# A change to a kernel

A Trainium2 kernel in Tile for eight cores. Each change is traced through the code before it is run; then its result is given, and at the end why.

## The inputs

From the reference program:

~~~python
kernel_name = 'mk_adaln_ffn_d2_seqx_r4_01d0be'
~~~

The reference program's inputs, by name, type and shape, before any split over the cores:

~~~text
x: bfloat16 [16, 256, 256]
cond_1024: bfloat16 [16, 256]
L0_cond_W: bfloat16 [256, 512]
L0_cond_b: bfloat16 [256]
L0_cond_alpha: bfloat16 [256]
L0_ffn_gate_w: bfloat16 [256, 8]
L0_ffn_gate_b: bfloat16 [8]
L0_ffn_w1: bfloat16 [8, 256, 1024]
L0_ffn_b1: bfloat16 [8, 1024]
L0_ffn_w2: bfloat16 [8, 1024, 256]
L0_ffn_b2: bfloat16 [8, 256]
L1_cond_router_w: bfloat16 [8, 256]
L1_cond_router_t_w: bfloat16 [8, 256]
L1_cond_router_bias: bfloat16 [8]
L1_cond_sw1: bfloat16 [512, 256]
L1_cond_sw3: bfloat16 [512, 256]
L1_cond_sw2: bfloat16 [256, 512]
L1_cond_rw1: bfloat16 [8, 128, 256]
L1_cond_rw2: bfloat16 [8, 256, 128]
L1_ffn_w1: bfloat16 [1024, 256]
L1_ffn_b1: bfloat16 [1024]
L1_ffn_w2: bfloat16 [256, 1024]
L1_ffn_b2: bfloat16 [256]
~~~

## The kernel

This version passes the check below. Parts that the changes do not touch are left out, as marked.

~~~python
import concourse.bass as bass
import concourse.tile as tile
from concourse import mybir
from concourse.masks import make_identity
from concourse.libnrt import PhysicalAddress, get_dma_mask_from_physical, logical_to_physical_core_id
BF = mybir.dt.bfloat16
F16 = mybir.dt.float16
F32 = mybir.dt.float32
U32 = mybir.dt.uint32
A = mybir.AluOpType
AF = mybir.ActivationFunctionType
AX = mybir.AxisListType
ET = mybir.EngineType
GROUP = [list(range(8))]
MAGIC = 12582912.0
D = 256
T = 256
NEWTON = 5
def input_shard_spec():
    s = ("core_a", "core_b", "hbm")
    return {"x": (s, None, None), "cond_1024": (s, None)}
def kernel(tc, ins, outs):
    nc = tc.nc
    with tc.sbuf_pool(name="const", bufs=1) as cp:
        K(tc, ins, outs[0], cp).run()
class K:
    def __init__(self, tc, ins, out, cp):
        self.tc, self.nc, self.ins, self.out = tc, tc.nc, ins, out
        self.cp = cp
        nc = tc.nc
        self.V, self.S, self.G, self.PE = nc.vector, nc.scalar, nc.gpsimd, nc.tensor
    def bank(self, shape, dt=F32, name="pt"):
        return self.ps.tile(shape, dt, name=name, tag="b", bufs=self.nb)
    def c(self, shape, dt, name):
        return self.cp.tile(shape, dt, name=name)
    def t(self, shape, dt, name):
        return self.tp.tile(shape, dt, name=name)
    def tc_tile(self, shape, dt, name):
        return self.tp.tile(shape, dt, name=name, bufs=1)
    def run(self):
        with self.tc.sbuf_pool(name="mw", bufs=1) as self.mw:
            self.load()
            self.nb = 2
            with self.tc.psum_pool(name="psh", bufs=1, reuse_waits="tile") as self.ps:
                self.head()
            with self.tc.psum_pool(name="psr", bufs=1, reuse_waits="tile") as self.prt:
                self.route_tiles()
                with self.tc.psum_pool(name="ps0", bufs=1, reuse_waits="tile") as self.ps, self.tc.sbuf_pool(name="rnnp", bufs=1) as self.tp:
                    self.rnn()
                self.nb = 6
                with self.tc.sbuf_pool(name="fall", bufs=1, reuse_waits="tile") as self.tp, self.tc.psum_pool(name="psf", bufs=1, reuse_waits="tile") as self.ps:
                    self.route0()
            with self.tc.sbuf_pool(name="moep", bufs=2, reuse_waits="tile") as self.tp, self.tc.psum_pool(name="ps1", bufs=1, reuse_waits="tile") as self.ps:
                with self.tc.manual_schedule(engines={ET.PE, ET.Activation, ET.DVE, ET.Pool, ET.SP}):
                    self.moe()
        with self.tc.sbuf_pool(name="late", bufs=1, reuse_waits="tile") as self.cp, self.tc.sbuf_pool(name="latet", bufs=3, reuse_waits="tile") as self.tp:
            self.land = self.c([128, 4, 8, D], BF, "land")
            self.pid = self.nc.partition_id()
            self.nb = 4
            with self.tc.psum_pool(name="ps2", bufs=1, reuse_waits="tile") as self.ps:
                with self.tc.manual_schedule(engines={ET.PE, ET.Activation, ET.DVE}):
                    self.cond1()
                    self.quant_x()
                    self.ffn1()
                self.store()
    def load(self):
        nc, ins, c = self.nc, self.ins, self.c
        sy, ac = nc.sync, nc.scalar
        mw = lambda shape, name: self.mw.tile(shape, BF, name=name)
        self.vec0 = c([128, 8], BF, "vec0")
        self.vec = c([90, 128], BF, "vec")
        flat = lambda nm: (ins[nm][:, :].flatten() if len(ins[nm].shape) == 2 else ins[nm][:]).rearrange("(n p) -> n p", p=128)
        col = lambda nm: (ins[nm][:, :].flatten() if len(ins[nm].shape) == 2 else ins[nm][:]).rearrange("(n p) -> p n", p=128)
        with nc.allow_non_contiguous_dma("a few hundred elements, one per partition"):
            sy.dma_start(self.vec0[:, 0:2], col("L0_cond_b"))
            self.brow = c([1, D], BF, "brow")
            ac.dma_start(self.brow[:], ins["L0_cond_b"][None, :])
            ac.dma_start(self.vec0[:, 2:4], col("L0_cond_alpha"))
            ac.dma_start(self.vec0[:, 4:8], col("cond_1024"))
        self.xT = c([128, 2, 512], BF, "xT")
        self.WT = c([128, 4, D], BF, "WT")
        xf = ins["x"][:, :, :].flatten_outer_dims()
        sy.dma_start_transpose(self.WT[:, 2:4], ins["L0_cond_W"][:, D:2 * D])
        sy.dma_start_transpose(self.xT[:, :, 0:T], xf[0:T, :])
        sy.dma_start_transpose(self.xT[:, :, T:2 * T], xf[T:2 * T, :])
        sy.dma_start_transpose(self.WT[:, 0:2], ins["L0_cond_W"][:, 0:D])
        self.ident = c([128, 128], BF, "ident")
        make_identity(nc, self.ident[:])
        r0 = 0
        for nm, n in [("L1_ffn_b1", 8), ("L1_ffn_b2", 2), ("L0_ffn_b1", 64), ("L0_ffn_b2", 16)]:
            nc.gpsimd.dma_start(self.vec[r0:r0 + n, :], flat(nm))
            r0 += n
        self.gw = c([128, 2, 8], BF, "gw")
        sy.dma_start(self.gw[:], ins["L0_ffn_gate_w"][:, :].rearrange("(k p) e -> p k e", p=128))
        self.gb_bc = c([128, 8], BF, "gb_bc")
        sy.dma_start(self.gb_bc[:], ins["L0_ffn_gate_b"][None, :].to_broadcast([128, 8]))
        self.w1s = mw([128, 8, 2, 1024], "w1s")
        self.w2s = mw([128, 8, 8, D], "w2s")
        self.f1 = mw([128, 8, D], "f1")
        self.f2 = mw([128, 2, 1024], "f2")
        for e in range(8):
            if e == 2:
                sy.dma_start(self.f1[:], ins["L1_ffn_w1"][:, :].rearrange("(o p) i -> p o i", p=128))
                sy.dma_start(self.f2[:], ins["L1_ffn_w2"][:, :].rearrange("(o p) i -> p o i", p=128))
            sy.dma_start(self.w1s[:, e], ins["L0_ffn_w1"][e].rearrange("(k p) f -> p k f", p=128))
            sy.dma_start(self.w2s[:, e], ins["L0_ffn_w2"][e].rearrange("(k p) f -> p k f", p=128))
        self.s13T = c([128, 2, 8, 128], BF, "s13T")
        self.s2T = c([128, 4, 2, 128], BF, "s2T")
        self.r1T = c([128, 2, 8, 128], BF, "r1T")
        self.r2T = c([128, 8, 2, 128], BF, "r2T")
        self.f1T = c([128, 8, 2, 128], BF, "f1T")
        self.f2T = c([128, 2, 8, 128], F16, "f2T")
        self.rb_bc = c([128, 8], BF, "rb_bc")
        sy.dma_start(self.rb_bc[:], ins["L1_cond_router_bias"][None, :].to_broadcast([128, 8]))
        self.fb2_bc = c([128, D], BF, "fb2_bc")
        sy.dma_start(self.fb2_bc[:], ins["L1_ffn_b2"][None, :].to_broadcast([128, D]))
        self.rw_tok = c([8, 2, D], BF, "rw_tok")
        sy.dma_start(self.rw_tok[:, 0, :], ins["L1_cond_router_w"][:, :])
        sy.dma_start(self.rw_tok[:, 1, :], ins["L1_cond_router_t_w"][:, :])
        m2 = lambda ap: ap.rearrange("p k a b -> p k (a b)")
        sy.dma_start_transpose(m2(self.s13T[:, :, 0:4]), ins["L1_cond_sw1"][:, :])
        sy.dma_start_transpose(m2(self.s13T[:, :, 4:8]), ins["L1_cond_sw3"][:, :])
        sy.dma_start_transpose(m2(self.r1T[:]), ins["L1_cond_rw1"][:, :, :].flatten_outer_dims())
        sy.dma_start_transpose(m2(self.s2T[:]), ins["L1_cond_sw2"][:, :])
        sy.dma_start_transpose(self.r2T[:].rearrange("p a b c -> p (a b c)").unsqueeze(1), ins["L1_cond_rw2"][:, :, :].flatten_outer_dims())
    def head(self):
        c, V, S, G, PE, ident = self.c, self.V, self.S, self.G, self.PE, self.ident
        self.vecT = c([128, 98], F32, "vecT")
        act0 = c([128, 1], F32, "act0")
        V.memset(act0[:], 0.0)
        self.S.activation(act0[:], act0[:], AF.Sigmoid)
        self.wz = wz = c([128, 512], BF, "wz")
        V.memset(wz[:], 0.0)
        self.ones1 = c([1, T], BF, "ones1")
        V.memset(self.ones1[:], 1.0)
        pw = self.bank([128, 512], F32, "pw")
        for i in range(9):
            PE.matmul(pw[:], wz[:, 0:128], wz[:], start=True, stop=True)
        self.ident16 = c([128, 128], F16, "ident16")
        V.tensor_copy(self.ident16[:], ident[:])
        self.nid16 = c([128, 128], F16, "nid16")
        V.tensor_scalar(self.nid16[:], ident[:], -1.0, None, op0=A.mult)
        V.tensor_copy(self.vecT[:, 0:8], self.vec0[:])
        vecT = self.vecT
        self.b0 = vecT[:, 0:2]
        self.leak = c([128, 2], F32, "leak")
# ... lines 147 to 172 left out
        c, V, G, PE, ident = self.c, self.V, self.G, self.PE, self.ident
# ... lines 174 to 195 left out
    def gates(self, s, pg, P):
        PE = self.PE
        for k in range(2):
            ks = slice(k * 128, (k + 1) * 128)
            for j in range(2):
                PE.matmul(pg[:, k, :], self.WT[:, 2 + j, ks], self.xT[:, j, s * T:(s + 1) * T], start=j == 0, stop=P is None and j == 1)
            if P is not None:
                for j in range(2):
                    PE.matmul(pg[:, k, :], self.Wh16[:, j, ks], P[:, j, 1:1 + T], start=False, stop=j == 1)
    def rnn(self):
        V, S, G, PE, t = self.V, self.S, self.G, self.PE, self.t
# ... lines 207 to 209 left out
        LAST = 4
        un = []
        K2 = range(2)
        one = lambda nm: self.ps.tile([128, T], F32, name=nm, tag=nm, bufs=1)
        prs = [one(f"pr{k}") for k in K2]
        pres = [one(f"pe{k}") for k in K2]
        for s in range(2):
# ... lines 217 to 221 left out
            z["pg"] = [one(f"pg{k}") if s else self.prt.tile([128, 512], F32, name=f"pg0{k}", tag=("psr", "ptk")[k], bufs=1) for k in K2]
# ... lines 223 to 226 left out
        def xpart(s):
            z = un[s]
            for k in K2:
                PE.matmul(z["pg"][k][:, 0:T], self.brow[:, k * 128:(k + 1) * 128], self.ones1[:], start=True, stop=False, skip_group_check=True)
        def zpart(s, it=0):
            z = un[s]
            for k in K2:
                ks = slice(k * 128, (k + 1) * 128)
                for j in K2:
                    PE.matmul(z["pg"][k][:, 0:T], self.WT[:, 2 + j, ks], self.xT[:, j, s * T:(s + 1) * T], start=it == LAST and j == 0, stop=j == 1, skip_group_check=True)
        def hpart(s, it, js):
            z = un[s]
            src = z["H"] if it in (1, LAST) else z["d"]
            if it:
                for j in js:
                    for k in K2:
                        PE.matmul(z["pg"][k][:, 0:T], self.Wh16[:, j, k * 128:(k + 1) * 128], src[:, j, 1:1 + T], start=False, stop=j == 1, skip_group_check=True)
        def sig(s, it, k):
            z = un[s]
            S.activation(z["g"][:, k, :], z["pg"][k][:, 0:T], AF.Sigmoid, bias=self.b0[:, k:k + 1] if it == LAST else 0.0)
        def mulu(s, it, k):
            z = un[s]
            V.tensor_tensor(z["u"][:, k, :], z["g"][:, k, :], z["x"][:, k, :], A.mult)
            if it == 0:
                V.tensor_tensor(z["u"][:, k, 0:1], z["u"][:, k, 0:1], self.lc[:, s, k:k + 1], A.add)
        def pre(s, it, k):
            z = un[s]
            if not it:
                return
            P = z["H"][:, k, 1:1 + T]
            if it < 3:
                PE.matmul(z["pe"][k][:], self.dle[:, k, :], P, start=True, stop=False)
            else:
                PE.matmul(z["pe"][k][:], id16[:], P, start=True, stop=False)
                PE.matmul(z["pe"][k][:], self.dal[:, k, :], P, start=False, stop=False)
            PE.matmul(z["pe"][k][:], id16[:], z["u"][:, k, :], start=False, stop=True)
        def tanh(s, it, k):
            z = un[s]
            dst = z["HT"] if it == LAST else z["f"]
            S.activation(dst[:, k, :], z["pe"][k][:] if it else z["u"][:, k, :], AF.Tanh)
        def sq(s, it, k):
            z = un[s]
            if it < 3 and k:
                S.activation(z["q"][:, k, :], z["f"][:, k, :], AF.Square)
            elif it < 3:
                V.tensor_tensor(z["q"][:, k, :], z["f"][:, k, :], z["f"][:, k, :], A.mult)
        def mm(s, it):
            z = un[s]
            if it == 3:
                G.tensor_tensor(z["m"][:], z["J"][:], z["H"][:, :, 1:1 + T], A.mult)
        def rpart(s, it, k):
            z = un[s]
            if not it:
                return
            PE.matmul(z["pr"][k][:], nid16[:], z["m"][:, k, :] if it == 3 else z["H"][:, k, 2:2 + T], start=True, stop=False)
            PE.matmul(z["pr"][k][:], id16[:], (z["HT"] if it == LAST else z["f"])[:, k, :], start=False, stop=True)
        def jac(s, it, k):
            z = un[s]
            if it < 3:
                a, b = (self.kleak[:, 2 + k:3 + k], self.kleak[:, k:k + 1]) if it == 0 else (self.nleak[:, k:k + 1], self.leak[:, k:k + 1])
                (G if k and it else V).tensor_scalar(z["J"][:, k, :], z["q"][:, k, :], a, b, op0=A.mult, op1=A.add)
        def scan(s, it, k):
            z = un[s]
            if it == 0:
                V.tensor_tensor_scan(z["H"][:, k, 2:2 + T], z["J"][:, k, :], z["f"][:, k, :], 0.0, op0=A.mult, op1=A.add)
            elif it < 3:
                V.tensor_tensor_scan(z["d"][:, k, 2:2 + T], z["J"][:, k, :], z["pr"][k][:], 0.0, op0=A.mult, op1=A.add)
            else:
                V.tensor_tensor_scan(z["H"][:, k, 2:2 + T], z["J"][:, k, :], z["pr"][k][:], self.vecT[:, 4 + 2 * s + k:5 + 2 * s + k], op0=A.mult, op1=A.add)
        def add(s, it, k):
            z = un[s]
            if it in (1, 2):
                G.tensor_tensor(z["H"][:, k, 2:2 + T], z["H"][:, k, 2:2 + T], z["d"][:, k, 2:2 + T], A.add)
# ... lines 300 to 327 left out
        with self.tc.manual_schedule(engines={ET.PE, ET.Activation, ET.DVE, ET.Pool}):
# ... lines 329 to 349 left out
            self.psr = self.prt.tile([128, 512], F32, name="psr", tag="psr", bufs=1)
            f = (1, LAST)
            def tail_warm(n):
                for i in range(n):
                    PE.matmul(pres[i % 2][:], self.wz[:, 0:128], self.wz[:, 0:T], start=True, stop=True)
# ... lines 355 to 364 left out
                pre(*f, k)
            for k in K2:
                tanh(*f, k)
            rpart(*f, 0)
            self.route_logits(1)
            rpart(*f, 1)
            for k in K2:
                S.activation(un[1]["q"][:, k, :], un[1]["pr"][k][:], AF.Square, accum_out=self.res[:, 2 + k:3 + k])
            self.route_mask(0)
            self.route_tok(0)
            self.route_max(1)
            tail_warm(4)
            self.route_mask(1, True)
            self.route_counts()
            self.route_tok(1)
            tail_warm(8)
    def slow_rnn(self):
        V, S, G, PE, t, tc = self.V, self.S, self.G, self.PE, self.tc_tile, self.tc
        H = [t([128, 2, 258], F16, f"sH{s}") for s in range(2)]
        g, u, f, q, d = (t([128, 2, T], F16, f"s{n}") for n in "gufqd")
        J = t([128, 2, T], F16, "sJ")
        for s in range(2):
            V.memset(H[s][:], 0.0)
            V.tensor_copy(H[s][:, :, 1:2], self.c16[:, s, :].unsqueeze(2))
        def sweep(s, out):
            pg = self.bank([128, 2, T], F32, "spg")
            pre = self.bank([128, 2, T], F32, "spre")
            self.gates(s, pg, H[s])
            for k in range(2):
                S.activation(g[:, k, :], pg[:, k, :], AF.Sigmoid, bias=self.b0[:, k:k + 1])
            V.tensor_tensor(u[:], g[:], self.xc[:, :, s * T:(s + 1) * T], A.mult)
            for k in range(2):
                V.scalar_tensor_tensor(pre[:, k, :], H[s][:, k, 1:1 + T], self.leak[:, k:k + 1], u[:, k, :], op0=A.mult, op1=A.add)
            S.activation(out, pre[:], AF.Tanh)
        with tc.For_i(0, T):
            for s in range(2):
                sweep(s, f[:])
                V.tensor_tensor(q[:], f[:], f[:], A.mult)
                V.tensor_tensor(u[:], f[:], H[s][:, :, 2:2 + T], A.subtract)
                for k in range(2):
                    V.tensor_scalar(J[:, k, :], q[:, k, :], self.nleak[:, k:k + 1], self.leak[:, k:k + 1], op0=A.mult, op1=A.add)
                    V.tensor_tensor_scan(d[:, k, :], J[:, k, :], u[:, k, :], 0.0, op0=A.mult, op1=A.add)
                V.tensor_tensor(H[s][:, :, 2:2 + T], H[s][:, :, 2:2 + T], d[:], A.add)
                V.tensor_scalar(H[s][:, :, 2:2 + T], H[s][:, :, 2:2 + T], 1.0, -1.0, op0=A.min, op1=A.max)
        for s in range(2):
            sweep(s, self.HT[:, :, s * T:(s + 1) * T])
    def absmax(self, i):
        V = self.V
        if i == 0:
            c = self.c
            self.sw1 = c([128, 8], F32, "sw1")
            self.sw2 = c([128, 2], F32, "sw2")
            self.am2 = c([128, 2, 4], F32, "am2")
        if i < 4:
            V.tensor_reduce(self.sw1[:, i * 2:i * 2 + 2], self.f1[:, i * 2:i * 2 + 2], AX.X, A.max, apply_absolute_value=True)
        else:
            i -= 4
            V.tensor_reduce(self.am2[:, i // 2, (i % 2) * 2:(i % 2) * 2 + 2], self.f2[:, i // 2, (i % 2) * 512:(i % 2) * 512 + 512].rearrange("p (a b) -> p a b", a=2), AX.X, A.max, apply_absolute_value=True)
    def scales(self, w):
        V, c = self.V, self.c
        if w == 0:
            self.isw = c([128, 10], F32, "isw")
            sw, isw = self.sw1, self.isw[:, 0:8]
        else:
            V.tensor_reduce(self.sw2[:], self.am2[:], AX.X, A.max)
            sw, isw = self.sw2, self.isw[:, 8:10]
        V.tensor_scalar(sw[:], sw[:], 1e-8, 1.0 / 127.0, op0=A.max, op1=A.mult)
        V.reciprocal(isw, sw[:])
    def quantise(self, i):
        G, isw = self.G, self.isw
        if i == 0:
            self.q1 = self.mw.tile([128, 8, D], BF, name="q1")
            self.q2w = self.mw.tile([128, 2, 1024], F16, name="q2w")
        q1, q2w = self.q1, self.q2w
        qt = self.t([128, 512], F32, "qt")
        if i < 4:
            for j in range(2):
                o = i * 2 + j
                G.tensor_scalar(qt[:, j * D:(j + 1) * D], self.f1[:, o, :], isw[:, o:o + 1], MAGIC, op0=A.mult, op1=A.add)
            G.tensor_scalar(q1[:, i * 2:i * 2 + 2, :].rearrange("p a b -> p (a b)"), qt[:], -MAGIC, 1.0, op0=A.add, op1=A.mult)
        else:
            o = i - 4
            sl = (slice(None), o // 2, slice((o % 2) * 512, (o % 2) * 512 + 512))
            G.tensor_scalar(qt[:], self.f2[sl], isw[:, 8 + o // 2:9 + o // 2], MAGIC, op0=A.mult, op1=A.add)
            G.tensor_scalar(q2w[sl], qt[:], -MAGIC, 1.0, op0=A.add, op1=A.mult)
    def prep(self):
        c, S, G, PE, ident = self.c, self.S, self.G, self.PE, self.ident
        self.rwT = c([128, 2, 2, 8], BF, "rwT")
        pr = self.bank([128, 4, 8], BF)
        for j in range(2):
            for k in range(2):
                PE.transpose(pr[:, j * 2 + k, :], self.rw_tok[:, j, k * 128:(k + 1) * 128], ident[:8, :8])
        S.copy(self.rwT[:].rearrange("p j k e -> p (j k) e"), pr[:])
        self.condbc = c([128, 4, 128], BF, "condbc")
        G.tensor_copy(self.condbc[:], self.condb[:].rearrange("p s c -> p (s c)").unsqueeze(2).to_broadcast([128, 4, 128]))
    def diagonals(self):
        G, c = self.G, self.c
        self.dg = c([128, 2, 2, 128], F32, "dgs")
        for j in range(2):
            for k in range(2):
                src = self.isw[:, 8 + k:9 + k] if j else self.sw2[:, k:k + 1]
                G.tensor_scalar(self.dg[:, j, k, :], self.identf[:], src, 0.0, op0=A.mult, op1=A.add)
        self.b1s = c([128, 8], F32, "b1s")
        G.tensor_tensor(self.b1s[:], self.vecT[:, 8:16], self.isw[:, 0:8], A.mult)
    def out_scales(self):
        c, S, G, PE = self.c, self.S, self.G, self.PE
        self.swb = c([128, 2, D], F32, "swb")
        pw = self.bank([128, 2, D])
        for j in range(2):
            for k in range(2):
                PE.matmul(pw[:, j, k * 128:(k + 1) * 128], self.ones[:], self.dg[:, j, k, :], start=True, stop=True)
        S.copy(self.swb[:], pw[:])
        self.b2r = c([128, D], F32, "b2r")
        G.tensor_tensor(self.b2r[:], self.swb[:, 1], self.fb2_bc[:], A.mult)
    def top2_tiles(self, tag):
        c = self.c
        return c([128, 4, 8], F32, tag + "mx"), c([128, 4, 8], U32, tag + "ix"), c([128, 4, 8], F32, tag + "ixf"), c([128, 2, 4, 8], F32, tag + "oh")
    def top2(self, scores, tiles):
        V = self.V
        mx, ix, ixf, oh = tiles
        for t in range(4):
            V.max(mx[:, t, :], scores[:, t, :])
        for t in range(4):
            V.max_index(ix[:, t, :], mx[:, t, :], scores[:, t, :])
        V.tensor_copy(ixf[:], ix[:])
        for j in range(2):
            V.tensor_tensor(oh[:, j], self.iota8[:].unsqueeze(1).to_broadcast([128, 4, 8]), ixf[:, :, j:j + 1].to_broadcast([128, 4, 8]), A.is_equal)
        return oh
    def route_tiles(self):
        c = self.c
        self.Htok = c([128, 4, 2, 128], BF, "Htok")
        self.lg = c([128, 4, 8], F32, "lg")
        self.mx = c([128, 4, 8], F32, "amx")
        self.ix = c([128, 4, 8], U32, "aix")
        self.oh = c([128, 2, 4, 8], F32, "aoh")
        self.m = c([128, 4, 8], BF, "m")
        self.rk1 = c([128, 4, 8], F32, "rk1")
        self.okr = c([128, 4], BF, "okr")
        self.ii = c([128, 17], mybir.dt.int32, "ii")
        self.slot_tiles = c([128, 8], F32, "off"), c([128, 4, 8], F32, "pslot"), c([128, 2, 4, 8], F32, "pj"), c([128, 8], F32, "pos")
        self.pos16 = c([128, 8], F16, "pos16")
        self.V.memset(self.slot_tiles[0][:], 0.0)
    def logit_bank(self, s):
        return self.psr[:, s * 64:s * 64 + 16].rearrange("p (t e) -> p t e", t=2)
    def route_logits(self, s):
        pl = self.logit_bank(s)
        for t in range(2):
            for k in range(2):
                self.PE.matmul(pl[:, t, :], self.HT[:, k, (2 * s + t) * 128:(2 * s + t + 1) * 128], self.gw16[:, k, :], start=k == 0, stop=k == 1)
    def route_max(self, s):
        V = self.V
        ts = slice(2 * s, 2 * s + 2)
        V.tensor_tensor(self.lg[:, ts], self.logit_bank(s), self.gb_bc[:].unsqueeze(1).to_broadcast([128, 2, 8]), A.add)
        for t in range(2 * s, 2 * s + 2):
            V.max(self.mx[:, t, :], self.lg[:, t, :])
        for t in range(2 * s, 2 * s + 2):
            V.max_index(self.ix[:, t, :], self.mx[:, t, :], self.lg[:, t, :])
    def converged(self):
        ok = self.okr
        self.V.tensor_scalar(ok[:], self.res[:], 1e-4, None, op0=A.is_le)
        for j in range(4):
            self.PE.matmul(self.psr[:, 448:449], self.onesb[:], ok[:, j:j + 1], start=j == 0, stop=j == 3)
    def route_tok(self, s):
        ts = slice(2 * s, 2 * s + 2)
        pt = self.prt.tile([128, 2, 2, 128], F16, name=f"ptk{s}", tag="ptk", bufs=1)
        for t in range(2):
            for k in range(2):
                tt = s * 2 + t
                self.PE.transpose(pt[:, t, k, :], self.HT[:, k, tt * 128:(tt + 1) * 128], self.ident16[:])
        self.S.copy(self.Htok[:, ts], pt[:])
    def route_mask(self, s, vote=False):
        V = self.V
        ts = slice(2 * s, 2 * s + 2)
        for j in range(2):
            V.tensor_tensor(self.oh[:, j, ts], self.iota8[:].unsqueeze(1).to_broadcast([128, 2, 8]), self.ix[:, ts, j:j + 1].to_broadcast([128, 2, 8]), A.is_equal)
        if vote:
            self.converged()
        V.tensor_tensor(self.m[:, ts], self.oh[:, 0, ts], self.oh[:, 1, ts], A.add)
    def route_counts(self):
        V, PE, m = self.V, self.PE, self.m
# ... lines 545 to 557 left out
    def route0(self):
        V, S, G, PE, c, nc = self.V, self.S, self.G, self.PE, self.c, self.nc
        _, v = nc.values_load_multi_w_load_instructions(self.ii[0:1, 0:17], min_val=0, max_val=1024, skip_runtime_bounds_check_because="counts of 512 tokens, in order, and of 512 votes")
        with self.tc.If(v[16] < 512):
            self.slow_rnn()
            for s in range(2):
# ... lines 564 to 570 left out
    def slots(self):
        V = self.V
        off, pslot, pj, pos = self.slot_tiles
        V.tensor_tensor(pslot[:], self.rk1[:], off[:].unsqueeze(1).to_broadcast([128, 4, 8]), A.add)
        V.tensor_tensor(pj[:], self.oh[:], pslot[:].unsqueeze(1).to_broadcast([128, 2, 4, 8]), A.mult)
        V.tensor_reduce(pos[:], pj[:].rearrange("p j t e -> p (j t) e"), AX.X, A.add)
        V.tensor_copy(self.pos16[:], pos[:])
    def positions(self):
        S, PE, c = self.S, self.PE, self.c
        pp = self.bank([8, 128], F16)
        PE.transpose(pp[:], self.pos16[:], self.ident16[:])
        self.posT = c([8, 128], F16, "posT")
        S.copy(self.posT[:], pp[:])
    def positions2(self):
        S, PE, c, posT = self.S, self.PE, self.c, self.posT
        self.posbc = c([128, 2, 512], F16, "posbc")
        for j in range(2):
            pb = self.bank([128, 512])
            for t in range(4):
                PE.matmul(pb[:, t * 128:(t + 1) * 128], self.sel16[:, j * 4 + t, :], posT[:], start=True, stop=True)
            S.copy(self.posbc[:, j, :], pb[:])
    def moe(self):
        nc, V, S, G, PE, c = self.nc, self.V, self.S, self.G, self.PE, self.c
        self.x1b = c([128, 2, 512], BF, "x1b")
        yT = [self.tc_tile([128, 1536], BF, f"yT{k}") for k in range(2)]
        py = [self.ps.tile([128, 512], F32, name=f"py{k}", tag=f"y{k}", bufs=1) for k in range(2)]
        OHT = self.OHT = c([128, 8, 512], BF, "OHT")
        ysl = self.ysl = c([128, 8, 2, 128], BF, "ysl")
        act1 = c([128, 1], F32, "act1")
        S.activation(act1[:], self.rk1[:, 0, 0:1], AF.Gelu)
        E = [dict() for _ in range(8)]
        yes = [[self.tc_tile([128, 512], BF, f"ye{k}{i}") for i in range(2)] for k in range(2)]
        for k in range(2):
            for i in range(2):
                G.memset(yes[k][i][:], 0.0)
        o2 = self.tc_tile([128, 8, 512], BF, "o2")
        def width(e, nm):
            eng = {"p": PE, "a": S, "v": V}[nm]
            r = eng.shape_register(e % 4)
            eng.move_shape([r], [[(1, self.cv[e])]])
            E[e][nm] = r
        def dy(e, ap, nm):
            if nm not in E[e]:
                width(e, nm)
            return ap.shape_from_register(E[e][nm])
        def onehot(e, ts):
            if ts[0] == 0:
                E[e]["OH"] = self.t([128, 4, 512], BF, "OH")
            for t in ts:
                V.tensor_scalar(dy(e, E[e]["OH"][:, t, :], "v"), dy(e, self.iota512[:], "v"), self.rk1[:, t, e:e + 1], None, op0=A.is_equal)
        def gather(e):
            xs = E[e]["xs"] = self.t([128, 2, 512], BF, "xs")
            for k in range(2):
                px = self.bank([128, 512])
                for t in range(4):
                    PE.matmul(dy(e, px[:], "p"), self.Htok[:, t, k, :], dy(e, E[e]["OH"][:, t, :], "p"), start=t == 0, stop=t == 3)
                if k and e < 2:
                    S.activation(dy(e, xs[:, k, :], "a"), dy(e, px[:], "a"), AF.Copy)
                else:
                    V.tensor_copy(dy(e, xs[:, k, :], "v"), dy(e, px[:], "v"))
        def up(e, f):
            if f == 0:
                E[e]["h1"] = self.t([128, 8, 512], BF, "h1")
            h1, xs = E[e]["h1"], E[e]["xs"]
            ph = self.bank([128, 512])
            for k in range(2):
                PE.matmul(dy(e, ph[:], "p"), self.w1s[:, e, k, f * 128:(f + 1) * 128], dy(e, xs[:, k, :], "p"), start=k == 0, stop=k == 1)
            bcol = self.vecT[:, 18 + e * 8 + f:19 + e * 8 + f]
            if f not in ((3, 7) if e >= 2 else (4,) if e else ()):
                S.activation(dy(e, h1[:, f, :], "a"), dy(e, ph[:], "a"), AF.Relu, bias=bcol)
            else:
                V.tensor_scalar(dy(e, h1[:, f, :], "v"), dy(e, ph[:], "v"), bcol, 0.0, op0=A.add, op1=A.max)
        def down(e, k):
            for f in range(8):
                PE.matmul(dy(e, py[k][:], "p"), self.w2s[:, e, f, k * 128:(k + 1) * 128], dy(e, E[e]["h1"][:, f, :], "p"), start=f == 0, stop=f == 7)
            bcol, dst = self.vecT[:, 82 + e * 2 + k:83 + e * 2 + k], yT[k][:, bass.ds(self.ov[e], 512)]
            if e < 5:
                ye = yes[k][e % 2]
                if k:
                    V.tensor_scalar(dy(e, ye[:], "v"), dy(e, py[k][:], "v"), bcol, None, op0=A.add)
                else:
                    S.activation(dy(e, ye[:], "a"), dy(e, py[k][:], "a"), AF.Identity, bias=bcol)
                nc.sync.dma_start(dst, ye[:])
            elif k:
                V.tensor_scalar(dst, py[k][:], bcol, None, op0=A.add)
            else:
                S.activation(dst, py[k][:], AF.Identity, bias=bcol)
        def oht(b):
            V.tensor_scalar(OHT[:, b, :], self.posbc[:, 0, :], self.iotap[:, b:b + 1], None, op0=A.is_equal)
            V.tensor_scalar(o2[:, b, :], self.posbc[:, 1, :], self.iotap[:, b:b + 1], None, op0=A.is_equal)
            G.tensor_tensor(OHT[:, b, :], OHT[:, b, :], o2[:, b, :], A.add)
        for k in range(2):
            PE.matmul(py[k][:], self.wz[:, 0:128], self.wz[:], start=True, stop=True)
        onehot(0, range(4))
        gather(0)
        pv = self.bank([128, 90], BF)
        PE.transpose(pv[:], self.vec[:], self.ident[:90, :90])
        S.copy(self.vecT[:, 8:98], pv[:])
        onehot(1, range(4))
        chores = {(0, 5): ((self.slots,),), (2, 5): ((oht, 0),), (2, 7): ((oht, 1),), (3, 5): ((oht, 2),), (3, 7): ((oht, 3),),
                  (4, 5): ((oht, 4),), (4, 7): ((oht, 5),), (5, 5): ((oht, 6),), (5, 7): ((oht, 7),)}
        def chore(e, f):
            for fn, *args in chores.get((e, f), ()):
                fn(*args)
        for e in range(8):
            for f in range(8):
                up(e, f)
                if f == 1 and e < 6:
                    onehot(e + 2, range(4))
                if f == 3:
                    if e < 7:
                        gather(e + 1)
                    if e:
                        down(e - 1, 0)
                if (e, f) == (1, 4):
                    self.positions()
                if (e, f) == (2, 1):
                    self.positions2()
                if f in (1, 5):
                    chore(e, f)
            if e:
                down(e - 1, 1)
            chore(e, 7)
            if e == 5:
                self.prep()
        down(7, 0)
        down(7, 1)
        pa = [[self.bank([128, 256]) for k in range(2)], []]
        def xpart(h, k):
            PE.matmul(pa[h][k][:], self.ident[:], self.xT[:, k, h * 256:h * 256 + 256], start=True, stop=False)
        for k in range(2):
            xpart(0, k)
        for k in range(2):
            if k:
                for i in range(2):
                    pa[1].append(self.ps.tile([128, 256], F32, name=f"pa1{i}", tag=f"y{i}", bufs=1))
                    xpart(1, i)
            for h in range(2):
                pt = self.bank([128, 4, 128], BF)
                for i in range(4):
                    b = h * 4 + i
                    PE.transpose(pt[:, i, :], yT[k][:, b * 128:(b + 1) * 128], self.ident[:])
                (V.tensor_copy if h else S.copy)(ysl[:, h * 4:h * 4 + 4, k, :], pt[:])
        for h in range(2):
            hs = slice(h * 256, h * 256 + 256)
            for k in range(2):
                for b in range(8):
                    PE.matmul(pa[h][k][:], ysl[:, b, k, :], OHT[:, b, hs], start=False, stop=b == 7)
                S.copy(self.x1b[:, k, hs], pa[h][k][:])
        for w in range(2):
            for i in range(4):
                self.absmax(4 * w + i)
            self.scales(w)
            for i in range(4):
                self.quantise(4 * w + i)
        self.diagonals()
    def logits1(self, ts):
        PE, pl = self.PE, self.pl
        for t in ts:
            for k in range(2):
                PE.matmul(pl[:, t, :], self.condbc[:, (t // 2) * 2 + k, :], self.rwT[:, 1, k, :], start=k == 0, stop=False)
            for k in range(2):
                PE.matmul(pl[:, t, :], self.x1b[:, k, t * 128:(t + 1) * 128], self.rwT[:, 0, k, :], start=False, stop=k == 1)
    def route1(self):
        V, S, PE, c = self.V, self.S, self.PE, self.c
        pl = self.pl
        sg = c([128, 4, 8], F32, "sg")
        S.activation(sg[:], pl[:], AF.Tanh, scale=0.5)
        V.tensor_scalar(sg[:], sg[:], 0.5, 0.5, op0=A.mult, op1=A.add)
        sel = c([128, 4, 8], F32, "sel")
        V.tensor_tensor(sel[:], sg[:], self.rb_bc[:].unsqueeze(1).to_broadcast([128, 4, 8]), A.add)
        oh = self.top2(sel, self.top2_tiles("b"))
        m = c([128, 4, 8], F32, "m1")
        V.tensor_tensor(m[:], oh[:, 0], oh[:, 1], A.add)
        ss = c([128, 4, 8], F32, "ss")
        V.tensor_tensor(ss[:], sg[:], m[:], A.mult)
        den = c([128, 4], F32, "den")
        V.tensor_reduce(den[:], ss[:], AX.X, A.add)
        ok = c([128, 4], F32, "ok")
        V.tensor_scalar(ok[:], den[:], 1e-9, None, op0=A.is_gt)
        rec = c([128, 4], F32, "rec")
        V.tensor_scalar(rec[:], den[:], 1e-9, None, op0=A.add)
        half = c([128, 4], F32, "half")
        V.tensor_scalar(half[:], ok[:], -0.5, 0.5, op0=A.mult, op1=A.add)
        V.reciprocal(rec[:], rec[:])
        V.tensor_tensor(rec[:], rec[:], ok[:], A.mult)
        bc = lambda a: a[:].unsqueeze(2).to_broadcast([128, 4, 8])
        V.tensor_tensor(m[:], m[:], bc(half), A.mult)
        V.tensor_tensor(ss[:], ss[:], bc(rec), A.mult)
        self.cb = c([128, 4, 8], BF, "cb")
        V.tensor_tensor(self.cb[:], ss[:], m[:], A.add)
    def spread(self):
        PE = self.PE
        pm = self.ps.tile([8, 512], BF, name="pm", tag="y0", bufs=1)
        for t in range(4):
            PE.transpose(pm[:, t * 128:(t + 1) * 128], self.cb[:, t, :], self.ident[:])
        cT = self.c([8, 512], BF, "cT")
        self.V.tensor_copy(cT[:], pm[:])
        self.wb = self.c([128, 8, 512], BF, "wb")
        nc = self.nc
        dr = nc.dram_tensor("cTd", [8, 512], BF)
        nc.sync.dma_start(dr[:, :], cT[:])
        for j in range(0, 8, 2):
            nc.sync.dma_start(self.wb[:, j:j + 2, :].rearrange("p a b -> p (a b)"), dr[j:j + 2, :].flatten()[None, :].to_broadcast([128, 1024]))
        for wT, q in ((self.f1T, self.q1), (self.f2T, self.q2w)):
            nc.sync.dma_start_transpose(wT[:].rearrange("p a b c -> p (a b) c"), q[:].rearrange("p a b -> p (a b)"))
    def warm(self, n):
        pw = self.bank([128, 512])
        for i in range(n):
            self.PE.matmul(pw[:], self.wz[:, 0:128], self.wz[:], start=True, stop=True)
    def step_size(self, mine, tag, floor, before, after):
        V, PE, c, tc = self.V, self.PE, self.c, self.tc
        ev = c([128, 9], F32, tag + "ev")
        self.G.memset(ev[:, 8:9], floor)
        land = ev[:, 0:8].unsqueeze(2)
        with tc.collective(replica_groups=GROUP, shared_outs=[land], sems=1) as cc:
            inc = cc.remote_dma_broadcast_einops(land, mine, remote_sem=cc.sems[0], repeat="R p f -> S p R f")
            later = before()
            cc.wait_inc(cc.sems[0], inc, acquire=[land])
        mx = c([128, 1], F32, tag + "mx")
        V.tensor_reduce(mx[:], ev[:], AX.X, A.max)
        dg = c([128, 128], F32, tag + "dg")
        V.tensor_scalar(dg[:], self.identf[:], mx[:], 1.0 / 255.0, op0=A.mult, op1=A.mult)
        p = self.ps.tile([128, 128], F32, name=tag + "p", tag="m", bufs=2)
        PE.matmul(p[:], self.ones[:], dg[:], start=True, stop=True)
        later = after(later)
        g = c([128, 2], F32, tag + "g")
        V.tensor_reduce(g[:, 0:1], p[:], AX.X, A.max)
        V.reciprocal(g[:, 1:2], g[:, 0:1])
        return g, later
    def rounded(self, dst, src, scale, bias, act, n):
        V, S = self.V, self.S
        h = self.t([128, 512], F16, "h16")
        if act:
            S.activation(h[:], src, AF.Identity, scale=scale, bias=bias)
        else:
            V.tensor_scalar(h[:], src, scale, bias, op0=A.mult, op1=A.add)
        V.tensor_scalar(dst, h[:], 1024.0, 1024.0, op0=A.max, op1=A.subtract)
    def cond1(self):
        V, S, PE, c, t = self.V, self.S, self.PE, self.c, self.t
        x1b = self.x1b
        HS = c([128, 12, 512], BF, "HS")
        gl = c([128, 8, 512], BF, "gl")
        self.k1024 = c([128, 1], F32, "k1024")
        self.G.memset(self.k1024[:], 1024.0)
        self.kmagic = c([128, 1], F32, "kmagic")
        self.G.memset(self.kmagic[:], MAGIC)
        self.ones16 = c([128, 128], F16, "ones16")
        self.G.memset(self.ones16[:], 1.0)
        mx2 = c([128, 2], F32, "mx2")
        self.pl = self.ps.tile([128, 4, 8], F32, name="pl", tag="y1", bufs=1)
        first = [self.ps.tile([128, 512], F32, name=f"pf{j}", tag="m", bufs=2) for j in range(2)]
        self.logits1((0, 1))
        for h in range(2):
            hs = slice(h * 256, h * 256 + 256)
            for j in range(2):
                for k in range(2):
                    PE.matmul(first[j][:, hs], self.r1T[:, k, j, :], x1b[:, k, hs], start=k == 0, stop=k == 1)
            if h == 0:
                self.logits1((2, 3))
        self.route1()
        order = [8, 9, 10, 11, 0, 1, 2, 3, 4, 5, 6, 7]
        def acc(i, k):
            j = order[i]
            lhsT = self.r2T[:, j, k, :] if j < 8 else self.s2T[:, j - 8, k, :]
            PE.matmul(pys[k][:], lhsT, HS[:, j, :], start=i == 0, stop=i == 11)
        for j in range(8):
            pA = first[j] if j < 2 else self.bank([128, 512])
            for k in range(2 if j >= 2 else 0):
                PE.matmul(pA[:], self.r1T[:, k, j, :], x1b[:, k, :], start=k == 0, stop=k == 1)
            S.activation(gl[:, j, :], pA[:], AF.Gelu)
        pys = [self.ps.tile([128, 512], F32, name=f"py{k}", tag=f"y{k}", bufs=1) for k in range(2)]
        for j in range(4):
            pA = self.ps.tile([128, 512], F32, name="pA", tag="m", bufs=2)
            pB = self.bank([128, 512])
            for k in range(2):
                PE.matmul(pA[:], self.s13T[:, k, j, :], x1b[:, k, :], start=k == 0, stop=k == 1)
            for k in range(2):
                PE.matmul(pB[:], self.s13T[:, k, 4 + j, :], x1b[:, k, :], start=k == 0, stop=k == 1)
            a = self.t([128, 512], BF, f"act{j}")
            S.activation(a[:], pA[:], AF.Silu)
            if j == 0:
                self.spread()
            V.tensor_tensor(HS[:, 8 + j, :], pB[:], a[:], A.mult)
            if j >= 2:
                for k in range(2):
                    acc(j - 2, k)
        for j in range(8):
            V.tensor_tensor(HS[:, j, :], gl[:, j, :], self.wb[:, j, :], A.mult)
        for i in range(2, 8):
            for k in range(2):
                acc(i, k)
        for k in range(2):
            for i in range(8, 12):
                acc(i, k)
            V.tensor_reduce(mx2[:, k:k + 1], pys[k][:], AX.X, A.max)
        mx1 = c([128, 1], F32, "mx1")
        V.tensor_reduce(mx1[:], mx2[:], AX.X, A.max)
        self.mx1, self.pys = mx1, pys
        self.x1s = c([128, 4, D], F32, "x1s")
    def quant_x(self):
        V, S, PE, c, t = self.V, self.S, self.PE, self.c, self.t
        def before():
            self.out_scales()
            return self.tokens(0)
        def after(px):
            self.x1scale(0, px)
            px = self.tokens(1)
            self.warm(3)
            return px
        self.c0, px = self.step_size(self.mx1[:], "ga", 3e-8, before, after)
        self.qx = c([128, 2, 512], BF, "qx")
        for k in range(2):
            self.rounded(self.qx[:, k, :], self.pys[k][:], self.c0[:, 1:2], self.k1024[:] if k else 1024.0, k == 1, k)
        S.copy(self.x1s[:, 1], px[:])
        self.G.tensor_tensor(self.x1s[:, 1], self.x1s[:, 1], self.swb[:, 1], A.mult)
    def tokens(self, i):
        PE = self.PE
        px = self.bank([128, D])
        tt = slice(i * 128, (i + 1) * 128)
        for k in range(2):
            PE.matmul(px[:, k * 128:(k + 1) * 128], self.xT[:, k, tt], self.ident[:], start=k == 0, stop=False, skip_group_check=True)
        for b in range(8):
            PE.matmul(px[:], self.OHT[:, b, tt], self.ysl[:, b].rearrange("p k d -> p (k d)"), start=False, stop=b == 7, skip_group_check=True)
        return px
    def x1scale(self, i, px):
        self.V.tensor_tensor(self.x1s[:, i], px[:], self.swb[:, 1], A.mult)
    def ffn1(self):
        V, S, G, PE, c, t = self.V, self.S, self.G, self.PE, self.c, self.t
        hs = c([128, 8, 512], F32, "hs")
        h16 = c([128, 8, 512], F16, "hh")
        hm = c([128, 8], F32, "hm")
        c1 = c([128, 8], F32, "c1")
        rb1 = c([128, 8], F32, "rb1")
        G.tensor_scalar(c1[:], self.sw1[:], self.c0[:, 0:1], 1.0 / 3.0, op0=A.mult, op1=A.mult)
        G.tensor_scalar(rb1[:], self.b1s[:], self.c0[:, 1:2], 3.0, op0=A.mult, op1=A.mult)
        G.tensor_scalar(rb1[:], rb1[:], MAGIC, MAGIC, op0=A.add, op1=A.subtract)
        G.tensor_tensor(rb1[:], rb1[:], c1[:], A.mult)
        for o in range(8):
            p = self.bank([128, 512]) if o < 4 else self.ps.tile([128, 512], F32, name=f"ph{o}", tag="m", bufs=2) if o < 6 else self.ps.tile([128, 512], F32, name=f"ph{o}", tag=f"y{o - 6}", bufs=1)
            for k in range(2):
                PE.matmul(p[:], self.f1T[:, o, k, :], self.qx[:, k, :], start=k == 0, stop=k == 1)
            V.tensor_reduce(hm[:, o:o + 1], p[:], AX.X, A.max)
            S.activation(hs[:, o, :], p[:], AF.Relu, scale=c1[:, o:o + 1], bias=rb1[:, o:o + 1])
        V.tensor_tensor(hm[:], hm[:], c1[:], A.mult)
        V.tensor_tensor(hm[:], hm[:], rb1[:], A.add)
        mx2 = c([128, 1], F32, "mxh")
        V.tensor_reduce(mx2[:], hm[:], AX.X, A.max)
        mc = c([128, D], F32, "mc")
        def before():
            px = [self.tokens(i) for i in (2, 3)]
            self.x1scale(2, px[0])
            pc = self.bank([128, D])
            for j in range(8):
                PE.matmul(pc[:], self.ones16[:], self.f2T[:, :, j, :], start=j == 0, stop=j == 7)
            S.activation(mc[:], pc[:], AF.Identity, scale=1024.0, bias=self.kmagic[:])
            return px[1]
        def after(px):
            self.x1scale(3, px)
            self.warm(4)
        s2c, _ = self.step_size(mx2[:], "gb", 1e-8, before, after)
        bb = c([128, D], F32, "bb")
        G.tensor_scalar(bb[:], self.b2r[:], s2c[:, 1:2], MAGIC, op0=A.mult, op1=A.add)
        po = [self.bank([128, D]) for i in range(4)]
        def quant(cs):
            V.tensor_scalar(h16[:, 4:8, cs], hs[:, 4:8, cs], s2c[:, 1:2], 1024.0, op0=A.mult, op1=A.add)
            S.activation(h16[:, 0:4, cs], hs[:, 0:4, cs], AF.Identity, scale=s2c[:, 1:2], bias=self.k1024[:])
        def down(i):
            for n, j in enumerate((4, 5, 6, 7, 0, 1, 2, 3)):
                PE.matmul(po[i][:], h16[:, j, i * 128:(i + 1) * 128], self.f2T[:, :, j, :], start=n == 0, stop=n == 7)
        def emit(i):
            tm = t([128, D], F32, "tmo")
            V.scalar_tensor_tensor(tm[:], po[i][:], s2c[:, 0:1], self.x1s[:, i], op0=A.mult, op1=A.add)
            V.tensor_tensor(self.land[:, i, 0], tm[:], self.swb[:, 0], A.mult)
        quant(slice(0, 128))
        quant(slice(128, 256))
        V.tensor_tensor(bb[:], bb[:], mc[:], A.subtract)
        V.tensor_scalar(bb[:], bb[:], s2c[:, 0:1], None, op0=A.mult)
        quant(slice(256, 512))
        for i in range(4):
            G.tensor_tensor(self.x1s[:, i], self.x1s[:, i], bb[:], A.add)
            down(i)
            emit(i)
    def store(self):
# ... lines 955 to 957 left out
        for h in range(3):
            nc.sync.dma_start(ov[:, 0, h, :], land[:, h, 0], cond=isroot)
        with tc.collective(replica_groups=GROUP, shared_outs=[land[:, h, 1:8] for h in range(4)], sems=4) as cc:
            for arm in tc.SwitchCoreId([ET.Pool]):
                me = arm.logical % 8
                root = arm.logical - me
# ... lines 964 to 977 left out
            for h in range(4):
                r0 = 1 if h < 3 else 0
                (nc.sync if h % 2 else nc.scalar).dma_start(ov[:, r0:, h, :], land[:, h, r0:], cond=isroot)
~~~

## The check

Each version is built for the chip and then run in the instruction-level simulator with its race detector on. The run must end, and the outputs must be finite and agree with the reference within bounds. A version can fail by a data race, a semaphore race, a deadlock, NaN or inf, wrong values, a read of memory that it has not written, or a refusal by the build. The simulator fills memory that was never written with NaN and refuses most reads of bytes that still belong to an earlier tile. Tile gives a tile its slot at its first write; tiles of one tag take their slots in the order in which the code first writes them, while other ready work may be reordered; a deadlock over slots is found when the kernel is built.

## Change 1, to the kernel above

~~~diff
--- before.py
+++ after.py
@@ -58,7 +58,7 @@
             self.pid = self.nc.partition_id()
             self.nb = 4
             with self.tc.psum_pool(name="ps2", bufs=1, reuse_waits="tile") as self.ps:
-                with self.tc.manual_schedule(engines={ET.PE, ET.Activation, ET.DVE}):
+                with self.tc.manual_schedule(engines={ET.PE, ET.Activation, ET.DVE, ET.SP}):
                     self.cond1()
                     self.quant_x()
                     self.ffn1()
@@ -818,7 +818,7 @@
         self.ones16 = c([128, 128], F16, "ones16")
         self.G.memset(self.ones16[:], 1.0)
         mx2 = c([128, 2], F32, "mx2")
-        self.pl = self.ps.tile([128, 4, 8], F32, name="pl", tag="y1", bufs=1)
+        self.pl = self.bank([128, 4, 8])
         first = [self.ps.tile([128, 512], F32, name=f"pf{j}", tag="m", bufs=2) for j in range(2)]
         self.logits1((0, 1))
         for h in range(2):
~~~

### Trace

1. Hunk one adds `ET.SP` to the `manual_schedule` set around `cond1`, `quant_x` and `ffn1`; it touches the order of the SP queue, no buffer. Hunk two moves `self.pl` from PSUM tag `y1` (one slot) to `self.bank([128, 4, 8])`, which is tag `b` with `self.nb = 4`, dtype F32, tile name `pt`.

2. Bank budget. Pool `ps2` holds `b` with 4 slots, `m` with 2, `y0` and `y1` with 1 each: 8 banks before and after. `pl` needs 4*8*4 = 128 bytes, inside one 2 KiB bank. The Trainium skill gives 8 banks per partition, so the sum still fits exactly.

3. Does the extra `b` tile starve the Gelu loop? First writes in tag `b` run: `pl` takes one slot, then `pA` for j=2, 3, 4 takes the other three, and j=5 needs a release. `pl` has one reader, `S.activation(sg[:], pl[:], AF.Tanh, scale=0.5)` in `route1`, called before the loop. On ACT the order is Tanh, then Gelu j=0, 1, 2 and so on. The Tanh needs only the sixteen logits matmuls, which PE issues before j=2. So j=5 gets the slot of `pl`, j=6 that of j=2, j=7 that of j=3. Then four `pB` tiles follow, each freed by its DVE multiply.

4. Could `logits1((2, 3))` find `pl` already replaced? Both logits calls precede every other `b` write, and the tile is held until the Tanh. No later code reads `self.pl`; `route1` goes on with `sg`.

5. Accumulation in the bank: for each t, `start=k == 0` on `condbc`, then three adding matmuls. Per the Trainium skill's PSUM page a `first_mm` clears the bits of the whole bank, not its data; groups t=0..3 are closed one after another, so finished sums stay. `first[j]` matmuls issued between the two calls lie in the `m` banks, with their own bits. Those bits do not mix.

6. Tag `y1` now starts with `pys[1]`, first written by `acc(0, 1)` at j=2, then `ph7` in `ffn1`. `pys[1]` is last read by `rounded` for k=1, before `ph7`. In `y0`, `pm` is written by `spread` at j=0 and copied to `cT`, ahead of `acc(0, 0)`. One fewer tenant in `y1` removes a wait and adds none.

7. The bank under `pl` may have belonged to a tile of `ps1`, such as `pa` or a `ysl` transpose. With `reuse_waits="tile"` the first write waits for that tile's readers. These are the copies to `x1b` and `ysl`, all earlier in program order and needing nothing from `cond1`.

8. SP now follows code order: `dr <- cT`, four `wb` loads, transposes of `q1` and `q2w`. The first waits for DVE's `cT` copy, which needs `pm` from PE and `cb` from `route1`. The loads read `dr` after it. Nothing DVE must do for `cT` depends on a transpose. On PE, `f2T` and `f1T` are read only in `ffn1`, after `spread`.

9. Does a `wb` load, now ahead of the transposes, need bytes still held by `q1` or `q2w`? In `mw`, `w1s` and `w2s` are 32 KiB each, `f1` and `f2` 4 each, so `q1` and `q2w` would stand near 72 to 80 KiB. If `late` starts there in code order, `land` 16, `HS` 12, `gl` 8, small tiles and `cT` near 1 put `wb` under about 47 KiB, over `w2s`, whose last reader is `down(7, ...)`. In first-write order `wb` lies lower still. Tiles near 72 KiB would be `hs` or `h16`, written after `f1T` is used. The placement is inferred, yet neither order gives a cycle.

10. Transposes and `step_size`: the broadcast follows both in the code. The Trainium skill's hang page warns that crossbar transposes must be kept apart from remote writes; Tile serialises transposes against remote-DMA sends. They depend on local `q1` and `q2w` only, so no core waits on a peer in a circle. Fixing SP order drops no semaphore: `moe` also lists SP, and its `ye` transfers still have data dependencies.

11. `store` is partly left out; its printed DMAs stand outside the manual block. The riskiest new access is the j=5 write into the bank of `pl`, closed by the Tanh that precedes all Gelus on ACT. The next is `wb` against `q1`, where placement is only inferred. The forecast is a pass.

Verdict before the run: it passes the check (chance of passing: 82 in 100).

### Result

The version deadlocked.

~~~text
concourse.bass_interp.DeadlockException: Deadlock detected!
Tile pt_1774 (needed by I-1775, InstMatmult from kernel.py::840) is waiting for a slot of tag 'b' of pool 'ps2' (bufs=4); all of that tag's slots are held by pt_1695, pt_1762, pt_1766, pt_1770.
If the tiles on a line above must be live at the same time, raise bufs= for their tag or give some of them another tag.
Core 0, ins I-1666, BassTilePoolBoundary (release boundary of pool mw) from kernel.py::41 deadlocked waiting for instruction I-1809, InstDmaTransposeAnt from kernel.py::776 to complete in instruction I-1666
Core 0, ins I-1666, BassTilePoolBoundary (release boundary of pool mw) from kernel.py::41 deadlocked waiting for instruction I-1810, InstDmaTransposeAnt from kernel.py::776 to complete in instruction I-1666
Core 0, ins I-1666, BassTilePoolBoundary (release boundary of pool mw) from kernel.py::41 deadlocked waiting for instruction I-4484, BassTileRelease from test.py::541 to start in instruction I-1666
Core 0, ins I-1666, BassTilePoolBoundary (release boundary of pool mw) from kernel.py::41 deadlocked waiting for instruction I-4483, BassTileRelease from test.py::541 to start in instruction I-1666
Core 0, ins I-1667, BassTilePoolBoundary (alloc boundary of pool late) from kernel.py::56 deadlocked waiting for instruction I-1666, BassTilePoolBoundary (release boundary of pool mw) from kernel.py::41 to start in instruction I-1667
Core 0, ins I-1689, InstMemset from kernel.py::815 deadlocked waiting for instruction I-1667, BassTilePoolBoundary (alloc boundary of pool late) from kernel.py::56 to complete in instruction I-1689
Core 0, ins I-1691, InstMemset from kernel.py::817 deadlocked waiting for instruction I-1667, BassTilePoolBoundary (alloc boundary of pool late) from kernel.py::56 to complete in instruction I-1691
[cut]
~~~

## Trying a fix

The message, cut at its end, shows a circle through a pool boundary. The release of `mw` (I-1666) waits for transposes I-1809 and I-1810 in `spread`, which read `q1` and `q2w` from `mw`; the allocation of `late` (I-1667) waits for that release. With `ET.SP` in the manual set, both transposes stand behind `dr <- cT` and the `wb` loads, whose `cT` and `wb` lie in `late`. Before, SP could issue them early. The full tag `b` is a consequence: pt_1695 is `pl`, whose Tanh writes `sg` in `late`; pt_1762, pt_1766 and pt_1770 belong to j=2, 3, 4, and pt_1774 to j=5. A repair can put both transposes ahead of every SP transfer that needs `late`. Reordering `spread` does so and keeps both hunks; dropping `ET.SP` or giving `b` more slots would not.

~~~diff
--- before.py
+++ after.py
@@ -769,10 +769,10 @@
         self.wb = self.c([128, 8, 512], BF, "wb")
         nc = self.nc
+        for wT, q in ((self.f1T, self.q1), (self.f2T, self.q2w)):
+            nc.sync.dma_start_transpose(wT[:].rearrange("p a b c -> p (a b) c"), q[:].rearrange("p a b -> p (a b)"))
         dr = nc.dram_tensor("cTd", [8, 512], BF)
         nc.sync.dma_start(dr[:, :], cT[:])
         for j in range(0, 8, 2):
             nc.sync.dma_start(self.wb[:, j:j + 2, :].rearrange("p a b -> p (a b)"), dr[j:j + 2, :].flatten()[None, :].to_broadcast([128, 1024]))
-        for wT, q in ((self.f1T, self.q1), (self.f2T, self.q2w)):
-            nc.sync.dma_start_transpose(wT[:].rearrange("p a b c -> p (a b) c"), q[:].rearrange("p a b -> p (a b)"))
     def warm(self, n):
         pw = self.bank([128, 512])
~~~

The transposes become the first SP work in the manual block. They read `q1` and `q2w`, filled in `moe`, and write `f1T` and `f2T` in `const`, so nothing they need lies in `late`. The pool `mw` can then close, `late` opens, and the Tanh frees `pl` for j=5. No tile or bank is added. The remaining risk is a second wait in the SP order or in the four slots of `b`, and it looks small. Chance of passing: 88 in 100.

The patched version passed the check.

The run confirms that putting both transposes ahead of the `cT` store clears the circle with both hunks kept; the patched version was not run on a chip. It cures the fault for the check and leaves tag `b` at four slots. The fixed order takes no usable freedom from the `cT` store and the `wb` loads: `cT` and `wb` lie in `late`, which cannot open until both transposes have read `q1` and `q2w`. The end of `moe` looks like another place for the transposes.

## Why change 1 failed

The deciding rule comes from the message: the alloc boundary of `late` waits for the whole release of `mw`, and so for the last reader of `mw`, even one traced after its `with` has ended. Before the change SP was outside the manual set, so ready transposes could overtake transfers that needed `late`. In code order they could not.

On a chip. The build stops while the instructions are being ordered, so no program exists and nothing reaches a chip.

The trace in hindsight. Step 8 went wrong: "Nothing DVE must do for `cT` depends on a transpose." It followed the data of `cT` but not the space, which lies in `late`. Step 9 asked about the space, then tested only byte overlap tile by tile and closed with "neither order gives a cycle". It reasoned as if each tile of `late` waited only for the bytes under it.

The code shows `q[:]` of two `mw` tiles read in `spread`, after the pool's `with` ends and behind `late` tiles on SP. That late read was the thing to follow; that the boundary waits for the whole of `mw` is what the message adds.

Step 3 named the right tile, j=5, but "needs only the sixteen logits matmuls" left out that the Tanh also needs room for `sg`, so step 11's "closed by the Tanh" falls with it. Step 10's "They depend on local `q1` and `q2w` only" is false as well: SP order adds what stands ahead of them. Step 11's doubt about `wb` against `q1` touched the right pair of pools, but for placement, not for order. The bank count in step 2 holds.

To carry over. When an engine is added to a `manual_schedule`, look on its queue for a last read of a closed pool's tile that now stands behind an instruction needing a tile of the pool that reuses that space. Count space as a dependency beside data.
